# A change to a kernel

A Trainium2 kernel in raw Bass. Each change is traced through the code before it is run; then its result is given, and at the end why.

## The inputs

From the reference program:

~~~python
kernel_name = 'mk_adaln_d2_jaxref_r8_9b8a67'
~~~

The reference program's inputs, by name, type and shape:

~~~text
L0_attn_x: float32 [1, 2048, 128]
L0_attn_A_log: float32 [256, 16]
L0_attn_W_in: float32 [128, 512]
L0_attn_b_in: float32 [512]
L0_attn_conv_w: float32 [256, 1, 3]
L0_attn_conv_b: float32 [256]
L0_attn_W_x: float32 [256, 96]
L0_attn_W_dt: float32 [64, 256]
L0_attn_b_dt: float32 [256]
L0_attn_W_out: float32 [256, 128]
L0_attn_b_out: float32 [128]
L0_ffn_Wg: float32 [8, 128]
L0_ffn_W1: float32 [8, 352, 128]
L0_ffn_W2: float32 [8, 128, 352]
L0_ffn_W3: float32 [8, 352, 128]
L0_c: float32 [1, 128]
L0_wmod: float32 [128, 768]
L1_attn_Wq: float32 [128, 1024]
L1_attn_Wk: float32 [128, 1024]
L1_attn_Wv: float32 [128, 1024]
L1_attn_Wo: float32 [1024, 128]
L1_attn_bo: float32 [128]
L1_attn_P: float32 [32, 64]
L1_ffn_router_w: float32 [8, 128]
L1_ffn_router_b: float32 [8]
L1_ffn_w_gate: float32 [8, 256, 128]
L1_ffn_w_up: float32 [8, 256, 128]
L1_ffn_w_down: float32 [8, 128, 256]
L1_c: float32 [1, 128]
L1_wmod: float32 [128, 768]
~~~

## The kernel

This version passes the check below. Parts that the changes do not touch are left out, as marked.

~~~python
import math
from contextlib import ExitStack
import concourse.bass as bass
from concourse import mybir
F32 = mybir.dt.float32
F32R = mybir.dt.float32r
BF16 = mybir.dt.bfloat16
ALU = mybir.AluOpType
ACT = mybir.ActivationFunctionType
AX = mybir.AxisListType
ds = bass.ds
P = 128
T = 2048
CH = 512
NC = T // CH
TPC = CH // P
NT = T // P
DI = 256
HV = DI // P
NS = 16
RK = 64
KW = 3
NE = 8
H0 = 352
H1 = 256
NH, DH, M = 16, 64, 32
NP = NH // 2
FE = NH * M
LN_EPS = 1e-5
FEAT_EPS = 1e-4
DN = DH ** -0.25
RATIO = M ** -0.5
def hidden_tiles(width):
    return [(j, min(P, width - j)) for j in range(0, width, P)]
def build(nc, a, out):
    top = ExitStack()
    with top:
        def sb(name, shape, dt=F32, on=top):
            return on.enter_context(nc.sbuf_tensor(name, shape, dt))
        live = []
        def sem(name):
            live.append(nc.alloc_semaphore(name))
            return live[-1]
        PS = top.enter_context(nc.psum_tensor("PS", [P, 8 * CH], F32))
        def bank(b, n=1):
            return PS[:, b * CH:(b + n) * CH]
        def product(pe, into, w, v, start=True, stop=True):
            pe.matmul(into, w[0], v[0], start=start, stop=False)
            pe.matmul(into, w[0], v[1], start=False, stop=False)
            return pe.matmul(into, w[1], v[0], start=False, stop=stop)
        x = sb("x", [P, T])
        h = sb("h", [P, T])
        ident = sb("ident", [P, P])
        mean_w = sb("mean_w", [P, P])
        ones = sb("ones", [P, P])
# ... lines 56 to 59 left out
        mod = sb("mod", [P, 2, 6])
# ... lines 61 to 68 left out
        def layernorm(tag, layer, shift_col, scale_col, parts=None):
            ctx = ExitStack()
            with ctx:
# ... lines 72 to 84 left out
                def _(pe):
                    for c in range(NC):
                        pe.matmul(PS[:, c * CH:(c + 1) * CH], mean_w[:], x[:, c * CH:(c + 1) * CH],
                                  start=True, stop=True).then_inc(mean_ready, 1)
                    for c in range(NC):
                        pe.wait_ge(squared, c + 1)
                        pe.matmul(PS[:, (NC + c) * CH:(NC + c + 1) * CH], mean_w[:], sq[:, c * CH:(c + 1) * CH],
                                  start=True, stop=True).then_inc(var_ready, 1)
                @block.vector
                def _(dve):
# ... lines 95 to 102 left out
                    for c in range(NC if parts else 0):
                        tok = slice(c * CH, (c + 1) * CH)
# ... lines 105 to 109 left out
                def _(act):
# ... lines 111 to 118 left out
                    for c in range(NC):
                        act.wait_ge(log_ready, c + 1)
                        act.activation(sq[:, c * CH:(c + 1) * CH], sq[:, c * CH:(c + 1) * CH], ACT.Exp,
                                       scale=-0.5).then_inc(rstd_ready, 1)
                    for c in range(NC):
                        act.wait_ge(normed, c + 1)
                        act.activation(h[:, c * CH:(c + 1) * CH], xc[:, c * CH:(c + 1) * CH], ACT.Identity,
                                       bias=mod[:, layer, shift_col:shift_col + 1],
                                       scale=mod[:, layer, scale_col:scale_col + 1]).then_inc(h_ready, 1)
        def route(tag, layer, den_eps, with_bias, cuts):
            ctx = ExitStack()
            with ctx:
# ... lines 131 to 140 left out
                shifted = sem(f"shifted_{tag}")
# ... lines 142 to 146 left out
                high_ready = sem(f"high_ready_{tag}")
                block = ctx.enter_context(nc.Block())
                @block.tensor
                def _(pe):
                    for t in range(NT):
                        mm = pe.matmul(PS[:, t * NE:(t + 1) * NE], h[:, t * P:(t + 1) * P], wg[:, layer, :],
                                       start=True, stop=True, skip_group_check=True)
                    mm.then_inc(logits_ready, 1)
                    pe.wait_ge(cw_ready, 1)
                    for t in range(NT):
                        mm = pe.transpose(PS[0:NE, (CH + t * P):(CH + (t + 1) * P)], eq[:, t, :], ident[:])
                    mm.then_inc(cwt_psum, 1)
                @block.gpsimd
                def _(pool):
                    for e in range(NE):
                        i = pool.memset(order[:, e:e + 1], float(NE - e))
                    i.then_inc(order_ready, 1)
                    pool.memset(cw_split[:], 0.0).then_inc(order_ready, 1)
                    for k, (whole, high, low, _) in enumerate(cuts):
                        pool.wait_ge(high_ready, k + 1)
                        pool.tensor_tensor(low, whole, high.bitcast(F32), ALU.subtract)
                @block.scalar
                def _(act):
                    for k, (whole, high, _, n) in enumerate(cuts):
                        if k == 3:
                            act.wait_ge(shifted, 1)
                            act.activation(pr[:], lg[:], ACT.Exp).then_inc(exp_ready, 1)
                        act.wait_ge(*n)
                        act.activation(high, whole, ACT.Copy).then_inc(high_ready, 1)
# ... lines 176 to 220 left out
        def experts(tag, width, wgate, wup, wdown, hp, gate_col, layer):
            ctx = ExitStack()
            with ctx:
# ... lines 224 to 241 left out
                high_ready = sem(f"hid_high_ready_{tag}")
# ... lines 243 to 253 left out
                def _(pe):
# ... lines 255 to 263 left out
                    def chunk(c, follows):
# ... lines 265 to 284 left out
                def _(act):
                    act.sem_inc(silu_ready, RG)
                    act.sem_inc(cwb_ready, 1)
                    def high(c, i):
# ... lines 289 to 292 left out
                    def chunk(c, follows):
                        for i, (e, j, o, m) in enumerate(tiles):
                            act.wait_ge(gate_ready, c * NI + i + 1)
                            act.wait_ge(weighed, c * NI + i + 1)
                            act.activation(sg[0:m, i % RH, :], bank(i % RG)[0:m], ACT.Silu).then_inc(silu_ready, 1)
                            if j == 0:
                                act.wait_ge(spread_ready, c * NE + e + 1)
                                act.wait_ge(weighed, c * NI + (RH + i - NJ))
                                act.activation(cwb[:, e % RW, :], bank(BW), ACT.Copy).then_inc(cwb_ready, 1)
                            lagging(i, HIGH_LAG, c, follows, high)
# ... lines 303 to 308 left out
                def _(pool):
                    pool.sem_inc(weighed, RH)
                    with pool.Fori(0, NC) as c:
                        for i, (e, j, o, m) in enumerate(tiles):
                            pool.wait_ge(silu_ready, c * NI + (RG + i + 1))
                            if j == 0:
                                pool.wait_ge(cwb_ready, c * NE + (e + 2))
                            pool.wait_ge(hid_ready, c * NI + i + (RU - RH + 1))
                            pool.tensor_tensor(sw[0:m, i % RH, :], sg[0:m, i % RH, :], cwb[0:m, e % RW, :],
                                               ALU.mult).then_inc(weighed, 1)
                @block.vector
                def _(dve):
                    dve.sem_inc(hid_ready, RU)
                    dve.sem_inc(added, 1)
                    def low(c, i):
# ... lines 324 to 327 left out
                    def add(c):
# ... lines 329 to 332 left out
                    def chunk(c, follows):
                        for i, (e, j, o, m) in enumerate(tiles):
                            dve.wait_ge(up_ready, c * NI + i + 1)
                            dve.wait_ge(weighed, c * NI + (RH + i + 1))
                            if follows or i >= RH:
                                dve.wait_ge(low_ready, c * NI + (i + 1 - RH))
                            dve.tensor_tensor(hid[0:m, i % RH, :], sw[0:m, i % RH, :],
                                              bank(RG + i % RU)[0:m], ALU.mult).then_inc(hid_ready, 1)
                            lagging(i, LOW_LAG, c, follows, low)
                            if i == DOWN_LAG and follows:
                                add(c - 1)
# ... lines 344 to 375 left out
        with blk:
            block = blk.enter_context(nc.Block())
            @block.sync
            def _(sp):
                for dst, src in small_loads:
                    sp.dma_start(dst, src).then_inc(s_load, 16)
# ... lines 382 to 396 left out
            def _(act):
                act.wait_ge(s_load, n_small)
                act.activation(cvec[:], cvec[:], ACT.Silu).then_inc(s_silu_c, 1)
                act.activation(a_neg[:], a_neg[:], ACT.Exp).then_inc(s_silu_c, 1)
            @block.tensor
            def _(pe):
                pe.wait_ge(s_silu_c, 1)
                for l in range(2):
                    for k in range(6):
                        mm = pe.matmul(PS[:, 6 * l + k:6 * l + k + 1], wmod[:, l, k * P:(k + 1) * P],
                                       cvec[:, l:l + 1], start=True, stop=True, skip_group_check=True)
                mm.then_inc(s_mod, 1)
# ... lines 409 to 433 left out
        def scan_inputs():
            ctx = ExitStack()
            with ctx:
# ... lines 437 to 461 left out
                def _(pool):
                    pool.memset(ur[:, :, 0:KW - 1], 0.0).then_inc(pad_ready, 1)
                @block.tensor
                def _(pe):
                    with pe.Fori(0, NC) as c:
# ... lines 467 to 474 left out
                        for j in range(HV):
                            pe.wait_ge(u_ready, c * HV + (HV + j + 1))
                            mm = pe.matmul(bank(4)[0:RK + 2 * NS], w_x[:, j, :], u[:, j, ds(c * CH, CH)],
# ... lines 478 to 519 left out
                def _(dve):
# ... lines 521 to 551 left out
                    for j in range(HV):
                        dve.wait_ge(soft_ln, j + 1)
                        dve.tensor_tensor(delta[:, j, :], delta[:, j, :], vmax[:, j, :], ALU.add).then_inc(delta_ready, 1)
                        dve.wait_ge(delta_ready, j + 1)
                        dve.tensor_tensor(u[:, j, :], u[:, j, :], delta[:, j, :], ALU.mult)
        def scan():
            ctx = ExitStack()
            with ctx:
                RB, RC, RP = 2, 4, 4
# ... lines 561 to 568 left out
                ob = sb("ob", [P, CH], on=ctx)
# ... lines 570 to 585 left out
                B_BANK, C_BANK, Y_BANK, O_BANK = 0, 2, 4, 6
                @block.tensor
                def _(pe):
                    pe.sem_inc(y_added, RP)
                    def add_y(c, n):
# ... lines 591 to 593 left out
                        for j in range(HV):
                            mm = pe.matmul(bank(Y_BANK + j), ident[:], prod[:, n % RP, j, :],
                                           start=(n == 0), stop=(n == NS - 1))
                        mm.then_inc(y_added, 1)
                    def project(c):
                        pe.wait_ge(yg_ready, c + 2)
                        pe.wait_ge(ob_ready, c + 1)
                        for j in range(HV):
                            mm = pe.matmul(bank(O_BANK), w_out[:, j, :], yg[:, j, :],
                                           start=(j == 0), stop=(j == HV - 1))
                        mm.then_inc(o_ready, 1)
                    def chunk(c, follows):
# ... lines 606 to 625 left out
                def _(act):
                    act.sem_inc(cs_ready, RB)
                    act.sem_inc(ob_ready, 1)
                    def project_out(c):
                        act.wait_ge(x_added, c + 1)
                        act.wait_ge(o_ready, c + 1)
                        act.activation(ob[:], bank(O_BANK), ACT.Identity, bias=ga_b[:],
                                       scale=mod[:, 0, 2:3]).then_inc(ob_ready, 1)
                    def chunk(c, follows):
                        if follows:
                            act.wait_ge(da_ready, c * NS * HV)
                        act.activation(dl[:], delta[:, :, ds(c * CH, CH)], ACT.Copy).then_inc(dl_ready, 1)
                        act.wait_ge(dl_ready, c + 1)
                        for n in range(NS):
                            act.wait_ge(st_ready, (c * NS + n) * HV + HV)
                            for j in range(HV):
                                act.activation(da[:, n % RB, j, :], dl[:, j, :], ACT.Exp,
                                               scale=a_neg[:, j, n:n + 1]).then_inc(da_ready, 1)
                            act.wait_ge(c_spread, c * NS + (n + 1))
                            act.wait_ge(prod_ready, c * NS + (n + NS - RC + 1))
                            act.activation(cs[:, n % RC, :],
                                           bank(C_BANK + n % RB), ACT.Copy).then_inc(cs_ready, 1)
# ... lines 648 to 654 left out
                def _(pool):
# ... lines 656 to 658 left out
                    pool.sem_inc(prod_ready, NS)
                    with pool.Fori(0, NC) as c:
                        for n in range(NS):
# ... lines 662 to 664 left out
                            pool.tensor_tensor(prod[:, n % RP], st[:, n],
                                               cs[:, n % RC, :].unsqueeze(1).broadcast_to([P, HV, CH]),
                                               ALU.mult).then_inc(prod_ready, 1)
                @block.vector
                def _(dve):
                    dve.sem_inc(db_ready, RB)
                    dve.sem_inc(st_ready, RB * HV)
                    dve.sem_inc(yg_ready, 1)
                    dve.sem_inc(x_added, 1)
                    dve.wait_ge(st_zero, 1)
                    def gate_y(c):
                        dve.wait_ge(y_added, c * NS + (RP + NS))
                        dve.tensor_tensor(yg[:], bank(Y_BANK, 2).rearrange("p (j t) -> p j t", j=HV),
                                          rg[:, :, ds(c * CH, CH)], ALU.mult).then_inc(yg_ready, 1)
                    def add_x(c):
                        dve.wait_ge(ob_ready, c + 2)
                        dve.tensor_tensor(x[:, ds(c * CH, CH)], x[:, ds(c * CH, CH)], ob[:],
                                          ALU.add).then_inc(x_added, 1)
                    def chunk(c, follows):
                        for n in range(NS):
                            dve.wait_ge(b_spread, c * NS + (n + 1))
                            dve.wait_ge(st_ready, (c * NS + n) * HV + HV)
                            dve.tensor_tensor(db[:, n % RB], u[:, :, ds(c * CH, CH)],
                                              bank(B_BANK + n % RB).unsqueeze(1).broadcast_to([P, HV, CH]),
                                              ALU.mult).then_inc(db_ready, 1)
                            dve.wait_ge(db_ready, c * NS + (RB + n + 1))
                            dve.wait_ge(prod_ready, c * NS + (n + 1))
                            for j in range(HV):
                                dve.wait_ge(da_ready, (c * NS + n) * HV + (j + 1))
                                dve.tensor_tensor_scan(st[:, n, j, :], da[:, n % RB, j, :], db[:, n % RB, j, :],
                                                       initial=st[:, n, j, CH - 1:CH],
                                                       op0=ALU.mult, op1=ALU.add).then_inc(st_ready, 1)
                            if n == YG_AT and follows:
                                gate_y(c - 1)
                            if n == X_AT and follows:
                                add_x(c - 1)
                    chunk(0, False)
                    with dve.Fori(1, NC) as c:
                        chunk(c, True)
                    gate_y(NC - 1)
                    add_x(NC - 1)
# ... lines 706 to 709 left out
        def expert_weights(on, layer, width):
# ... lines 711 to 713 left out
            high = [sb(f"{w.name}_high", list(w.shape), F32R, on=on) for w in whole]
            low = [sb(f"{w.name}_low", list(w.shape), F32R, on=on) for w in whole]
            return nj, whole, high, low
        def expert_pieces(nj, whole, high, low, width, loaded):
            cuts = []
            for e in range(0, NE, 2):
                for k, unit in enumerate((width, width, nj)):
                    span = slice(e * unit, (e + 2) * unit)
                    cuts.append((whole[k][:, span], high[k][:, span], low[k][:, span], loaded(e, k)))
            return cuts
        eb = ExitStack()
# ... lines 725 to 727 left out
        ld = ExitStack()
        with ld:
            block = ld.enter_context(nc.Block())
            @block.gpsimd
            def _(pool):
                for e in range(NE):
                    i = pool.memset(whole0[2][H0 - full:P, (e + 1) * nj0 - 1, :], 0.0)
                i.then_inc(s_pad0, 1)
            @block.sync
            def _(sp):
                for e in range(0, NE, 2):
                    span = slice(e * H0, (e + 2) * H0)
                    sp.dma_start(whole0[0][:, span], a["w1_0"][:, span]).then_inc(s_w0[e // 2][0], 16)
                    sp.dma_start(whole0[1][:, span], a["w3_0"][:, span]).then_inc(s_w0[e // 2][1], 16)
                    for f in (e, e + 1):
                        sp.dma_start(whole0[2][:, f * nj0:(f + 1) * nj0 - 1, :],
                                     a["w2_0"][f, 0:full, :].rearrange("(j p) d -> p j d", p=P)
                                     ).then_inc(s_w0[e // 2][2], 16)
                        sp.dma_start(whole0[2][0:H0 - full, (f + 1) * nj0 - 1, :],
                                     a["w2_0"][f, full:H0, :]).then_inc(s_w0[e // 2][2], 16)
        layernorm("f0", 0, 3, 4, hp0)
        route("f0", 0, 1e-20, False, expert_pieces(
            nj0, whole0, high0, low0, H0, lambda e, k: (s_w0[e // 2][k], 64 if k == 2 else 16)))
        experts("f0", H0, *[(high0[k], low0[k]) for k in range(3)], hp0, 5, 0)
        eb.close()
        nc.clear_and_free_semaphores(live)
# ... lines 754 to 811 stand in the diff
        fk = sb("fk", [P, NT, FE], on=fb)
        fq = sb("fq", [P, NT, FE], on=fb)
        kmax = sb("kmax", [P, NT], on=fb)
        def heads(v):
            return v.rearrange("p (h m) -> p h m", m=M)
        def wide_m(v):
            return v.unsqueeze(2).broadcast_to([P, NH, M])
# ... lines 819 to 931 stand in the diff
                km_row = sem("km_row")
                km_b = sem("km_b")
                kneg = sem("kneg")
                k_exp = sem("k_exp")
# ... lines 936 to 942 stand in the diff
                cwo_psum = sem("cwo_psum")
                block = ctx.enter_context(nc.Block())
# ... lines 945 to 950 stand in the diff
                    dve.wait_ge(km_t, 1)
                    dve.tensor_reduce(km[0:1, 1:2], PS[0:1, 0:P], axis=AX.X, op=ALU.max).then_inc(km_row, 1)
                    dve.wait_ge(km_b, 1)
                    dve.tensor_scalar(km[:, 2:3], PS[:, CH:CH + 1], -1.0, None, ALU.mult).then_inc(kneg, 1)
                    with dve.Fori(0, NT) as t:
# ... lines 956 to 963 stand in the diff
                        for i in range(2):
                            o = (p % 2) * 2 * M + i * M
                            dve.tensor_copy(ctxt[i * DH:(i + 1) * DH, p, o:o + M],
                                            PS[i * DH:(i + 1) * DH,
                                               4 * CH + p * 2 * M + i * M:4 * CH + p * 2 * M + (i + 1) * M]
                                            ).then_inc(ctxt_ready, 1)
                @block.scalar
                def _(act):
                    act.wait_ge(kneg, 1)
                    with act.Fori(0, NT) as t:
                        k = fk[:, ds(t, 1), :].rearrange("p a f -> p (a f)")
# ... lines 975 to 980 stand in the diff
                def _(pe):
                    pe.wait_ge(k_step, 1)
                    pe.transpose(PS[0:1, 0:P], km[:, 0:1], ident[:]).then_inc(km_t, 1)
                    pe.wait_ge(km_row, 1)
# ... lines 985 to 998 stand in the diff
                        mm = pe.matmul(PS[:, 5 * CH + g * P:5 * CH + (g + 1) * P], ctxt[:, p, :], wo[:, p, :],
                                       start=(p % 2 == 0), stop=(p % 2 == 1), skip_group_check=True)
                    mm.then_inc(cwo_psum, 1)
        ksum = sb("ksum", [P, FE], on=fb)
        cwo = sb("cwo", [P, FE // P, P], on=fb)
        def attend():
            ctx = ExitStack()
            with ctx:
                G = FE // P
                qk = sb("qk", [P, 2, FE], on=ctx)
                den = sb("den", [P, 2, 2, NH], on=ctx)
                qs = sb("qs", [P, 2, FE], on=ctx)
                qt = sb("qt", [P, G, CH], on=ctx)
                ob = sb("ob1", [P, CH], on=ctx)
                qk_ready = sem("qk_ready")
                den_step = sem("den_step")
                qs_ready = sem("qs_ready")
                qt_psum = sem("qt_psum")
                qt_ready = sem("qt_ready")
                o1_ready = sem("o1_ready")
                ob1_ready = sem("ob1_ready")
                x1_added = sem("x1_added")
                block = ctx.enter_context(nc.Block())
                @block.gpsimd
                def _(pool):
                    pool.sem_inc(qk_ready, 2)
                    with pool.Fori(0, NC) as c:
                        for t in range(TPC):
                            q = fq[:, ds(c * TPC + t, 1), :].rearrange("p a f -> p (a f)")
                            pool.wait_ge(qs_ready, c * TPC + (t + 1))
                            pool.tensor_tensor(qk[:, t % 2, :], q, ksum[:], ALU.mult).then_inc(qk_ready, 1)
                @block.vector
# ... lines 1031 to 1037 stand in the diff
                            dve.tensor_reduce(den[:, r, 0, :], heads(qk[:, r, :]), axis=AX.X,
                                              op=ALU.add).then_inc(den_step, 1)
                            dve.wait_ge(den_step, 2 * (c * TPC) + (2 * t + 1))
                            dve.reciprocal(den[:, r, 1, :], den[:, r, 0, :]).then_inc(den_step, 1)
                            dve.wait_ge(den_step, 2 * (c * TPC) + (2 * t + 2))
                            dve.wait_ge(qt_psum, c * TPC + (t + 1))
# ... lines 1044 to 1052 stand in the diff
                    with pe.Fori(0, NC) as c:
                        for t in range(TPC):
                            r = t % 2
                            pe.wait_ge(qs_ready, c * TPC + (t + 3))
                            pe.wait_ge(qt_ready, c * TPC + (t + 1))
                            for g in range(G):
                                mm = pe.transpose(PS[:, r * CH + g * P:r * CH + (g + 1) * P],
                                                  qs[:, r, g * P:(g + 1) * P], ident[:])
                            mm.then_inc(qt_psum, 1)
                        pe.wait_ge(qt_ready, c * TPC + (TPC + 2))
                        pe.wait_ge(ob1_ready, c + 1)
                        for g in range(G):
                            mm = pe.matmul(bank(2), cwo[:, g, :], qt[:, g, :], start=(g == 0), stop=(g == G - 1))
                        mm.then_inc(o1_ready, 1)
                @block.scalar
                def _(act):
                    act.sem_inc(qt_ready, 2)
                    act.sem_inc(ob1_ready, 1)
                    with act.Fori(0, NC) as c:
                        for t in range(TPC):
                            r = t % 2
                            act.wait_ge(qt_psum, c * TPC + (t + 3))
                            act.activation(qt[:, :, t * P:(t + 1) * P],
                                           bank(r).rearrange("p (g t) -> p g t", g=G), ACT.Copy).then_inc(qt_ready, 1)
                        act.wait_ge(o1_ready, c + 1)
                        act.wait_ge(x1_added, c + 1)
                        act.activation(ob[:], bank(2), ACT.Identity, bias=ga_bo[:],
                                       scale=mod[:, 1, 2:3]).then_inc(ob1_ready, 1)
# ... lines 1081 to 1084 left out
        tb.close()
        wb = ExitStack()
# ... lines 1087 to 1089 left out
        ld = ExitStack()
        with ld:
            block = ld.enter_context(nc.Block())
            @block.sync
            def _(sp):
                sp.dma_start(whole1[0][:], a["w1_1"]).then_inc(s_w1[0], 16)
                sp.dma_start(whole1[1][:], a["w3_1"]).then_inc(s_w1[1], 16)
                sp.dma_start(whole1[2][:], a["w2_1"].rearrange("(j p) d -> p j d", p=P)).then_inc(s_w1[2], 16)
# ... lines 1098 to 1102 left out
        fin = ExitStack()
        with fin:
            block = fin.enter_context(nc.Block())
            @block.sync
            def _(sp):
                sp.dma_start(out, x[:]).then_inc(s_out, 16)
                sp.wait_ge(s_out, 16)
def kernel(**inputs):
# ... lines 1111 to 1118 left out
    arrays = {
        "x": lay(i["L0_attn_x"][0].T),
        "c": lay(np.concatenate([i["L0_c"], i["L1_c"]], axis=0).T),
# ... lines 1122 to 1150 left out
~~~

## The check

Each version is built for the chip and then run in the instruction-level simulator with its race detector on. The run must end, and the outputs must be finite and agree with the reference within bounds. A version can fail by a data race, a semaphore race, a deadlock, NaN or inf, wrong values, a read of memory that it has not written, or a refusal by the build. The simulator fills memory that was never written with NaN and refuses most reads of bytes that still belong to an earlier tile.

## Change 1, to the kernel above

~~~diff
--- before.py
+++ after.py
@@ -754,58 +754,75 @@
         nc.all_engine_barrier()
         live.clear()
         tb = ExitStack()
-        wq = sb("wq", [P, NH * DH], on=tb)
-        wk = sb("wk", [P, NH * DH], on=tb)
         wv = sb("wv", [P, NH * DH], on=tb)
         wo = sb("wo", [P, NP, P], on=tb)
-        wqt = sb("wqt", [P, NP, P], on=tb)
-        wkt = sb("wkt", [P, NP, P], on=tb)
         bo = sb("bo", [P, 1], on=tb)
-        pt2 = sb("pt2", [P, 2 * M], on=tb)
-        wqp = sb("wqp", [P, FE], on=tb)
-        wkp = sb("wkp", [P, FE], on=tb)
-        pair_ones = sb("pair_ones", [P, 2], on=tb)
         ga_bo = sb("ga_bo", [P, 1], on=tb)
-        attn_loads = [(wq[:], a["wq"]), (wk[:], a["wk"]), (wv[:], a["wv"]), (bo[:], a["bo"]),
-                      (wo[:], a["wo"].rearrange("(j p) d -> p j d", p=P)),
-                      (wqt[:], a["wqt"].rearrange("(j p) d -> p j d", p=P)),
-                      (wkt[:], a["wkt"].rearrange("(j p) d -> p j d", p=P)),
-                      (pt2[0:DH, 0:M], a["pt"]), (pt2[DH:P, M:2 * M], a["pt"])]
-        s_wa = sem("s_wa")
-        zero_ready = sem("zero_ready")
-        feat_w_ready = sem("feat_w_ready")
-        ld = ExitStack()
-        with ld:
-            block = ld.enter_context(nc.Block())
-            @block.sync
-            def _(sp):
-                sp.wait_ge(zero_ready, 1)
-                for dst, src in attn_loads:
-                    sp.dma_start(dst, src).then_inc(s_wa, 16)
-            @block.gpsimd
-            def _(pool):
-                pool.memset(pt2[:], 0.0).then_inc(zero_ready, 1)
-                pool.memset(pair_ones[:], 0.0).then_inc(zero_ready, 1)
-                pool.wait_ge(zero_ready, 2)
-                pool.memset(pair_ones[0:DH, 0:1], 1.0)
-                pool.memset(pair_ones[DH:P, 1:2], 1.0)
-            @block.tensor
-            def _(pe):
-                pe.wait_ge(s_wa, 16 * len(attn_loads))
-                for b, wt in enumerate((wqt, wkt)):
-                    for p in range(NP):
-                        mm = pe.matmul(PS[:, b * CH + p * 2 * M:b * CH + (p + 1) * 2 * M], wt[:, p, :], pt2[:],
-                                       start=True, stop=True, skip_group_check=True)
-                    mm.then_inc(feat_w_ready, 1)
-            @block.scalar
-            def _(act):
-                for b, w in enumerate((wqp, wkp)):
-                    act.wait_ge(feat_w_ready, b + 1)
-                    act.activation(w[:], bank(b), ACT.Copy, scale=DN)
-            @block.vector
-            def _(dve):
-                dve.wait_ge(s_wa, 16 * len(attn_loads))
-                dve.tensor_tensor(ga_bo[:], mod[:, 1, 2:3], bo[:], ALU.mult)
+        wq2, wk2, wqp2, wkp2 = ([sb(f"{n}_{k}", [P, m], F32R, on=tb) for k in ("high", "low")]
+                                for n, m in (("wq", NH * DH), ("wk", NH * DH), ("wqp", FE), ("wkp", FE)))
+        def attention_weights():
+            ctx = ExitStack()
+            with ctx:
+                wq = sb("wq", [P, NH * DH], on=ctx)
+                wk = sb("wk", [P, NH * DH], on=ctx)
+                wqt = sb("wqt", [P, NP, P], on=ctx)
+                wkt = sb("wkt", [P, NP, P], on=ctx)
+                pt2 = sb("pt2", [P, 2 * M], on=ctx)
+                wp = sb("wp", [P, 2, FE], on=ctx)
+                zero_ready = sem("zero_ready")
+                pt_loaded = sem("pt_loaded")
+                t_loaded = [sem(f"wt_loaded_{k}") for k in "kq"]
+                w_loaded = [sem(f"w_loaded_{k}") for k in "kq"]
+                rest_loaded = sem("rest_loaded")
+                wp_psum = sem("wp_psum")
+                wp_ready = sem("wp_ready")
+                wp_high = sem("wp_high")
+                high_ready = sem("w_high_ready")
+                block = ctx.enter_context(nc.Block())
+                @block.sync
+                def _(sp):
+                    sp.wait_ge(zero_ready, 1)
+                    sp.dma_start(pt2[0:DH, 0:M], a["pt"]).then_inc(pt_loaded, 16)
+                    sp.dma_start(pt2[DH:P, M:2 * M], a["pt"]).then_inc(pt_loaded, 16)
+                    for k, (t, n) in enumerate(((wkt, "wkt"), (wqt, "wqt"))):
+                        sp.dma_start(t[:], a[n].rearrange("(j p) d -> p j d", p=P)).then_inc(t_loaded[k], 16)
+                    for k, (t, n) in enumerate(((wk, "wk"), (wq, "wq"))):
+                        sp.dma_start(t[:], a[n]).then_inc(w_loaded[k], 16)
+                    sp.dma_start(bo[:], a["bo"]).then_inc(rest_loaded, 16)
+                    sp.dma_start(wv[:], a["wv"]).then_inc(rest_loaded, 16)
+                    sp.dma_start(wo[:], a["wo"].rearrange("(j p) d -> p j d", p=P)).then_inc(rest_loaded, 16)
+                @block.tensor
+                def _(pe):
+                    pe.wait_ge(pt_loaded, 32)
+                    for b, wt in enumerate((wkt, wqt)):
+                        pe.wait_ge(t_loaded[b], 16)
+                        for p in range(NP):
+                            mm = pe.matmul(PS[:, b * CH + p * 2 * M:b * CH + (p + 1) * 2 * M], wt[:, p, :], pt2[:],
+                                           start=True, stop=True, skip_group_check=True)
+                        mm.then_inc(wp_psum, 1)
+                @block.scalar
+                def _(act):
+                    for b, (w, w2) in enumerate(((wk, wk2), (wq, wq2))):
+                        act.wait_ge(wp_psum, b + 1)
+                        act.activation(wp[:, b, :], bank(b), ACT.Copy, scale=DN).then_inc(wp_ready, 1)
+                        act.wait_ge(w_loaded[b], 16)
+                        act.activation(w2[0][:], w[:], ACT.Copy).then_inc(high_ready, 1)
+                @block.gpsimd
+                def _(pool):
+                    pool.memset(pt2[:], 0.0).then_inc(zero_ready, 1)
+                    for b, (w, w2) in enumerate(((wk, wk2), (wq, wq2))):
+                        pool.wait_ge(high_ready, b + 1)
+                        pool.tensor_tensor(w2[1][:], w[:], w2[0][:].bitcast(F32), ALU.subtract)
+                @block.vector
+                def _(dve):
+                    for b, w2 in enumerate((wkp2, wqp2)):
+                        dve.wait_ge(wp_ready, b + 1)
+                        dve.tensor_copy(w2[0][:], wp[:, b, :]).then_inc(wp_high, 1)
+                        dve.wait_ge(wp_high, b + 1)
+                        dve.tensor_tensor(w2[1][:], wp[:, b, :], w2[0][:].bitcast(F32), ALU.subtract)
+                    dve.wait_ge(rest_loaded, 48)
+                    dve.tensor_tensor(ga_bo[:], mod[:, 1, 2:3], bo[:], ALU.mult)
+        attention_weights()
         layernorm("a1", 1, 0, 1)
         fb = ExitStack()
         hx = sb("hx", [P, NT, P], on=fb)
@@ -819,113 +836,125 @@
         def features():
             ctx = ExitStack()
             with ctx:
-                hs = sb("hs", [P, CH], on=ctx)
-                sq = sb("sq", [P, 2, NP, CH], on=ctx)
-                dg = sb("dg", [P, 2, 2, NH], on=ctx)
+                HS = 2
+                hs = sb("hs", [P, HS, CH], on=ctx)
+                hs_high = sb("hs_high", [P, HS, CH], F32R, on=ctx)
+                hs_low = sb("hs_low", [P, HS, CH], F32R, on=ctx)
+                sq = sb("sq", [P, 2, NH, DH], on=ctx)
+                half = sb("half", [P, 2, NH, DH // 2], on=ctx)
+                dg = sb("dg", [P, 2, NH], on=ctx)
                 mq = sb("mq", [P, 2, NH], on=ctx)
-                bq = sb("bq", [P, 2, NH], on=ctx)
+                hs_copied = sem("hs_copied")
                 hs_ready = sem("hs_ready")
-                proj_ready = sem("proj_ready")
-                sq_ready = sem("sq_ready")
-                dd_ready = sem("dd_ready")
-                dg_ready = sem("dg_ready")
-                dg_read = sem("dg_read")
-                k_read = sem("k_read")
                 hx_psum = sem("hx_psum")
                 hx_ready = sem("hx_ready")
+                dd_ready = [sem(f"dd_ready_{k}") for k in "kq"]
+                proj_ready = [sem(f"proj_ready_{k}") for k in "kq"]
+                sq_ready = [sem(f"sq_ready_{k}") for k in "kq"]
+                half_ready = [sem(f"half_ready_{k}") for k in "kq"]
+                dg_ready = [sem(f"dg_ready_{k}") for k in "kq"]
                 q_max = sem("q_max")
                 q_bias = sem("q_bias")
-                q_shift = sem("q_shift")
+                shifted = [sem(f"shifted_{k}") for k in "kq"]
                 q_exp = sem("q_exp")
                 block = ctx.enter_context(nc.Block())
-                OPS = 2 * NP
+                DD, PR, HX = (0, 3), (1, 4), 6
+                weights = ((wkp2, wk2), (wqp2, wq2))
+                @block.tensor
+                def _(pe):
+                    def tile(c, g, t):
+                        k1 = c * TPC + t
+                        tok = slice(t * P, (t + 1) * P)
+                        stat = [v[:, g, tok] for v in (hs_high, hs_low)]
+                        for s, (wd, wp) in enumerate(weights):
+                            if s == 0:
+                                pe.wait_ge(hs_ready, c + 1)
+                            pe.wait_ge(shifted[s], k1 + 1)
+                            product(pe, bank(DD[s]), stat, [w[:] for w in wd]).then_inc(dd_ready[s], 1)
+                            pe.wait_ge(sq_ready[s], k1 + 1)
+                            for b in range(2):
+                                mm = product(pe, bank(PR[s] + b), stat, [w[:, b * CH:(b + 1) * CH] for w in wp])
+                            mm.then_inc(proj_ready[s], 1)
+                        pe.wait_ge(hx_ready, k1 + 1)
+                        pe.transpose(PS[:, HX * CH:HX * CH + P], hs[:, g, tok], ident[:]).then_inc(hx_psum, 1)
+                    with pe.Fori(0, NC, HS) as c:
+                        for g in range(HS):
+                            for t in range(TPC):
+                                tile(c + g, g, t)
+                @block.scalar
+                def _(act):
+                    for k in sq_ready:
+                        act.sem_inc(k, 1)
+                    act.sem_inc(hx_ready, 1)
+                    with act.Fori(0, NC) as c:
+                        for t in range(TPC):
+                            k1 = c * TPC + t
+                            for s in range(2):
+                                act.wait_ge(half_ready[s], k1 + 1)
+                                act.wait_ge(proj_ready[s], k1 + 1)
+                                act.activation(sq[:, s].rearrange("p h e -> p (h e)"), bank(PR[s], 2), ACT.Square,
+                                               scale=DN * math.sqrt(0.5)).then_inc(sq_ready[s], 1)
+                            act.wait_ge(hx_psum, k1 + 1)
+                            act.activation(hx[:, ds(k1, 1), :].rearrange("p a d -> p (a d)"),
+                                           PS[:, HX * CH:HX * CH + P], ACT.Copy).then_inc(hx_ready, 1)
+                            act.wait_ge(shifted[1], k1 + 2)
+                            q = fq[:, ds(k1, 1), :].rearrange("p a f -> p (a f)")
+                            act.activation(q, q, ACT.Exp)
+                @block.gpsimd
+                def _(pool):
+                    for k in half_ready:
+                        pool.sem_inc(k, 1)
+                    with pool.Fori(0, NT) as t:
+                        for s in range(2):
+                            pool.wait_ge(sq_ready[s], t + 2)
+                            pool.wait_ge(dg_ready[s], t + 1)
+                            pool.tensor_tensor(half[:, s], sq[:, s, :, 0:DH // 2], sq[:, s, :, DH // 2:DH],
+                                               ALU.add).then_inc(half_ready[s], 1)
                 @block.vector
                 def _(dve):
-                    dve.sem_inc(k_read, 2)
-                    dve.sem_inc(q_shift, 2)
-                    with dve.Fori(0, NC) as c:
-                        dve.wait_ge(dd_ready, c * TPC + 1)
-                        dve.tensor_copy(hs[:], h[:, ds(c * CH, CH)]).then_inc(hs_ready, 1)
-                        for t in range(TPC):
-                            r = t % 2
-                            dve.wait_ge(dd_ready, c * TPC + (t + 2))
-                            dve.wait_ge(dg_read, c * TPC + (t + 2))
-                            dve.tensor_reduce(kmax[:, ds(c * TPC + t, 1)], bank(2 + r), axis=AX.X, op=ALU.max)
-                            dve.tensor_tensor(fk[:, ds(c * TPC + t, 1), :].rearrange("p a (h m) -> p (a h) m", m=M),
-                                              heads(bank(2 + r)), wide_m(dg[:, r, 0, :]),
-                                              ALU.subtract).then_inc(k_read, 1)
-                            dve.tensor_reduce(mq[:, r, :], heads(bank(4 + r)), axis=AX.X,
-                                              op=ALU.max).then_inc(q_max, 1)
-                            dve.wait_ge(q_max, c * TPC + (t + 1))
-                            dve.tensor_tensor(bq[:, r, :], mq[:, r, :], dg[:, r, 1, :], ALU.add).then_inc(q_bias, 1)
-                            dve.wait_ge(q_bias, c * TPC + (t + 1))
-                            dve.tensor_tensor(fq[:, ds(c * TPC + t, 1), :].rearrange("p a (h m) -> p (a h) m", m=M),
-                                              heads(bank(4 + r)), wide_m(bq[:, r, :]),
-                                              ALU.subtract).then_inc(q_shift, 1)
-                @block.tensor
-                def _(pe):
-                    pe.sem_inc(dd_ready, 1)
-                    with pe.Fori(0, NC) as c:
-                        for i in range(OPS):
-                            w = (wk, wq)[i // NP]
-                            p = i % NP
-                            pe.wait_ge(sq_ready, c * OPS + (i + 1))
-                            pe.matmul(bank(i % 2), w[:, p * P:(p + 1) * P], h[:, ds(c * CH, CH)],
-                                      start=True, stop=True).then_inc(proj_ready, 1)
-                        pe.wait_ge(hs_ready, c + 1)
-                        pe.wait_ge(sq_ready, c * OPS + (OPS + 2))
-                        for t in range(TPC):
-                            r = t % 2
-                            tok = slice(t * P, (t + 1) * P)
-                            pe.wait_ge(dg_read, c * TPC + (t + 1))
-                            for s in range(2):
-                                for p in range(NP):
-                                    col = 6 * CH + s * NH + 2 * p
-                                    mm = pe.matmul(PS[:, col:col + 2], sq[:, s, p, tok], pair_ones[:],
-                                                   start=True, stop=True, skip_group_check=True)
-                            mm.then_inc(dg_ready, 1)
-                            pe.wait_ge(hx_ready, c * TPC + (t + 1))
-                            pe.transpose(PS[:, 7 * CH:7 * CH + P], hs[:, tok],
-                                         ident[:]).then_inc(hx_psum, 1)
-                            pe.wait_ge(k_read, c * TPC + (t + 1))
-                            pe.matmul(bank(2 + r), hs[:, tok], wkp[:], start=True, stop=True)
-                            pe.wait_ge(q_shift, c * TPC + (t + 1))
-                            pe.matmul(bank(4 + r), hs[:, tok], wqp[:], start=True, stop=True).then_inc(dd_ready, 1)
-                @block.scalar
-                def _(act):
-                    act.sem_inc(sq_ready, 2)
-                    act.sem_inc(dg_read, 1)
-                    act.sem_inc(hx_ready, 1)
-                    with act.Fori(0, NC) as c:
-                        for i in range(OPS):
-                            act.wait_ge(proj_ready, c * OPS + (i + 1))
-                            act.activation(sq[:, i // NP, i % NP, :], bank(i % 2), ACT.Square,
-                                           scale=DN * math.sqrt(0.5)).then_inc(sq_ready, 1)
-                        for t in range(TPC):
-                            r = t % 2
-                            act.wait_ge(dg_ready, c * TPC + (t + 1))
-                            act.wait_ge(q_shift, c * TPC + (t + 1))
-                            act.activation(dg[:, r].rearrange("p s h -> p (s h)"),
-                                           PS[:, 6 * CH:6 * CH + 2 * NH],
-                                           ACT.Copy).then_inc(dg_read, 1)
-                            act.wait_ge(hx_psum, c * TPC + (t + 1))
-                            act.activation(hx[:, ds(c * TPC + t, 1), :].rearrange("p a d -> p (a d)"),
-                                           PS[:, 7 * CH:7 * CH + P],
-                                           ACT.Copy).then_inc(hx_ready, 1)
-                    with act.Fori(0, NT) as t:
-                        act.wait_ge(q_shift, t + 3)
-                        q = fq[:, ds(t, 1), :].rearrange("p a f -> p (a f)")
-                        act.activation(q, q, ACT.Exp).then_inc(q_exp, 1)
-                @block.gpsimd
-                def _(pool):
-                    for t in range(NT):
-                        pool.wait_ge(q_exp, t + 1)
-                        pool.tensor_scalar(fq[:, t, :], fq[:, t, :], FEAT_EPS, RATIO, ALU.add, ALU.mult)
+                    for k in (*shifted, *dg_ready):
+                        dve.sem_inc(k, 1)
+                    def take(c, g):
+                        dve.tensor_copy(hs[:, g, :], h[:, ds(c * CH, CH)]).then_inc(hs_copied, 1)
+                        dve.tensor_copy(hs_high[:, g, :], h[:, ds(c * CH, CH)]).then_inc(hs_copied, 1)
+                        dve.wait_ge(hs_copied, 2 * c + 2)
+                        dve.tensor_tensor(hs_low[:, g, :], hs[:, g, :], hs_high[:, g, :].bitcast(F32),
+                                          ALU.subtract).then_inc(hs_ready, 1)
+                    def tile(k1):
+                        dve.wait_ge(dd_ready[0], k1 + 1)
+                        dve.tensor_reduce(kmax[:, ds(k1, 1)], bank(DD[0]), axis=AX.X, op=ALU.max)
+                        dve.wait_ge(dd_ready[1], k1 + 1)
+                        dve.tensor_reduce(mq[:, 0, :], heads(bank(DD[1])), axis=AX.X, op=ALU.max).then_inc(q_max, 1)
+                        dve.wait_ge(half_ready[0], k1 + 2)
+                        dve.tensor_reduce(dg[:, 0, :], half[:, 0], axis=AX.X, op=ALU.add).then_inc(dg_ready[0], 1)
+                        dve.wait_ge(dg_ready[0], k1 + 2)
+                        dve.tensor_tensor(fk[:, ds(k1, 1), :].rearrange("p a (h m) -> p (a h) m", m=M),
+                                          heads(bank(DD[0])), wide_m(dg[:, 0, :]), ALU.subtract).then_inc(shifted[0], 1)
+                        dve.wait_ge(half_ready[1], k1 + 2)
+                        dve.tensor_reduce(dg[:, 1, :], half[:, 1], axis=AX.X, op=ALU.add).then_inc(dg_ready[1], 1)
+                        dve.wait_ge(dg_ready[1], k1 + 2)
+                        dve.wait_ge(q_max, k1 + 1)
+                        dve.tensor_tensor(mq[:, 1, :], mq[:, 0, :], dg[:, 1, :], ALU.add).then_inc(q_bias, 1)
+                        dve.wait_ge(q_bias, k1 + 1)
+                        dve.tensor_tensor(fq[:, ds(k1, 1), :].rearrange("p a (h m) -> p (a h) m", m=M),
+                                          heads(bank(DD[1])), wide_m(mq[:, 1, :]), ALU.subtract).then_inc(shifted[1], 1)
+                    take(0, 0)
+                    with dve.Fori(0, NC - HS, HS) as c:
+                        for g in range(HS):
+                            take(c + (g + 1), (g + 1) % HS)
+                            for t in range(TPC):
+                                tile((c + g) * TPC + t)
+                    take(NC - 1, 1)
+                    for t in range(TPC * HS):
+                        tile((NC - HS) * TPC + t)
         def context():
             ctx = ExitStack()
             with ctx:
                 km = sb("km", [P, 4], on=ctx)
                 gt = sb("gt", [P, FE], on=ctx)
+                kacc = sb("kacc", [P, FE], on=ctx)
+                kacc_step = sem("kacc_step")
+                ks_psum = sem("ks_psum")
                 ctxt = sb("ctxt", [P, NP, P], on=ctx)
                 k_step = sem("k_step")
                 km_t = sem("km_t")
@@ -936,7 +965,6 @@
                 fk_ready = sem("fk_ready")
                 gt_psum = sem("gt_psum")
                 gt_ready = sem("gt_ready")
-                ks_ready = sem("ks_ready")
                 ctx_psum = sem("ctx_psum")
                 ctxt_ready = sem("ctxt_ready")
                 ctxt_zero = sem("ctxt_zero")
@@ -945,6 +973,12 @@
                 @block.gpsimd
                 def _(pool):
                     pool.memset(ctxt[:], 0.0).then_inc(ctxt_zero, 1)
+                    pool.memset(kacc[:], 0.0).then_inc(kacc_step, 1)
+                    with pool.Fori(0, NT) as t:
+                        pool.wait_ge(kacc_step, t + 1)
+                        pool.wait_ge(fk_ready, t + 1)
+                        pool.tensor_tensor(kacc[:], kacc[:], fk[:, ds(t, 1), :].rearrange("p a f -> p (a f)"),
+                                           ALU.add).then_inc(kacc_step, 1)
                 @block.vector
                 def _(dve):
                     dve.tensor_reduce(km[:, 0:1], kmax[:], axis=AX.X, op=ALU.max).then_inc(k_step, 1)
@@ -956,8 +990,9 @@
                         dve.wait_ge(k_exp, t + 1)
                         k = fk[:, ds(t, 1), :].rearrange("p a f -> p (a f)")
                         dve.tensor_scalar(k, k, FEAT_EPS, RATIO, ALU.add, ALU.mult).then_inc(fk_ready, 1)
-                    dve.wait_ge(gt_psum, 1)
-                    dve.tensor_copy(ksum[:], bank(3)).then_inc(ks_ready, 1)
+                    with dve.Fori(0, NT) as t:
+                        q = fq[:, ds(t, 1), :].rearrange("p a f -> p (a f)")
+                        dve.tensor_scalar(q, q, FEAT_EPS, RATIO, ALU.add, ALU.mult)
                     dve.wait_ge(ctxt_zero, 1)
                     dve.wait_ge(ctx_psum, NP)
                     for p in range(NP):
@@ -975,6 +1010,8 @@
                         act.activation(k, k, ACT.Exp, bias=km[:, 2:3]).then_inc(k_exp, 1)
                     act.wait_ge(gt_psum, 1)
                     act.activation(gt[:], bank(2), ACT.Copy).then_inc(gt_ready, 1)
+                    act.wait_ge(ks_psum, 1)
+                    act.activation(ksum[:], bank(3), ACT.Copy)
                     act.wait_ge(cwo_psum, 1)
                     act.activation(cwo[:].rearrange("p g d -> p (g d)"), bank(5), ACT.Copy)
                 @block.tensor
@@ -985,14 +1022,15 @@
                     pe.matmul(PS[:, CH:CH + 1], ones[0:1, :], km[0:1, 1:2], start=True, stop=True).then_inc(km_b, 1)
                     for t in range(NT):
                         pe.wait_ge(fk_ready, t + 1)
-                        pe.matmul(bank(2), hx[:, t, :], fk[:, t, :], start=(t == 0), stop=(t == NT - 1))
-                        mm = pe.matmul(bank(3), ones[:], fk[:, t, :], start=(t == 0), stop=(t == NT - 1))
+                        mm = pe.matmul(bank(2), hx[:, t, :], fk[:, t, :], start=(t == 0), stop=(t == NT - 1))
                     mm.then_inc(gt_psum, 1)
                     pe.wait_ge(gt_ready, 1)
                     for p in range(NP):
                         pe.matmul(PS[:, 4 * CH + p * 2 * M:4 * CH + (p + 1) * 2 * M], wv[:, p * P:(p + 1) * P],
                                   gt[:, p * 2 * M:(p + 1) * 2 * M], start=True, stop=True,
                                   skip_group_check=True).then_inc(ctx_psum, 1)
+                    pe.wait_ge(kacc_step, NT + 1)
+                    pe.matmul(bank(3), ones[:], kacc[:], start=True, stop=True).then_inc(ks_psum, 1)
                     pe.wait_ge(ctxt_ready, 2 * NP)
                     for p in range(NP):
                         g = p // 2
@@ -1031,7 +1069,11 @@
                 def _(dve):
                     dve.sem_inc(qs_ready, 2)
                     dve.sem_inc(x1_added, 1)
-                    with dve.Fori(0, NC) as c:
+                    def add_x(c):
+                        dve.wait_ge(ob1_ready, c + 2)
+                        dve.tensor_tensor(x[:, ds(c * CH, CH)], x[:, ds(c * CH, CH)], ob[:],
+                                          ALU.add).then_inc(x1_added, 1)
+                    def chunk(c, follows):
                         for t in range(TPC):
                             r = t % 2
                             dve.wait_ge(qk_ready, c * TPC + (t + 3))
@@ -1044,9 +1086,12 @@
                             dve.tensor_tensor(heads(qs[:, r, :]),
                                               fq[:, ds(c * TPC + t, 1), :].rearrange("p a (h m) -> p (a h) m", m=M),
                                               wide_m(den[:, r, 1, :]), ALU.mult).then_inc(qs_ready, 1)
-                        dve.wait_ge(ob1_ready, c + 2)
-                        dve.tensor_tensor(x[:, ds(c * CH, CH)], x[:, ds(c * CH, CH)], ob[:],
-                                          ALU.add).then_inc(x1_added, 1)
+                            if t == 1 and follows:
+                                add_x(c - 1)
+                    chunk(0, False)
+                    with dve.Fori(1, NC) as c:
+                        chunk(c, True)
+                    add_x(NC - 1)
                 @block.tensor
                 def _(pe):
                     pe.sem_inc(qt_psum, 2)
~~~

### Trace

1. Hunks in order.
 - Weights: wq, wk and their transposes move into a closing context. New F32R pairs wq2, wk2, wqp2, wkp2; staging wp; split semaphores for pt, transposes, whole weights and the rest.
 - features(): hs, hs_high, hs_low with HS=2 slots; sq [P,2,NH,DH]; half, dg, mq. Banks DD=(0,3), PR=(1,4) two banks each, HX=6. All five engine programs are rewritten.
 - context(): kacc sum on Pool, bank 3 now one matmul, ksum copy moved to ScalarE, fq scaling moved to VectorE.
 - attend(): add_x of chunk c-1 delayed to t==1 of chunk c.

2. attention_weights. `pool.memset(pt2[:], 0.0).then_inc(zero_ready, 1)` precedes both pt2 DMAs, which the SP engine issues after waiting for it. PE waits `pt_loaded, 32`, the full total of two DMAs, then each t_loaded at 16. rest_loaded totals 3*16=48, the waited value. Bank b is read by ScalarE after wp_psum b+1, while PE may write the other bank, so there is no bank collision. VectorE waits wp_ready before copying and wp_high before reading the high half; Pool waits high_ready, whose increment follows the w_loaded wait. GpSimd touches only SBUF. No fault here.

3. Space. tb holds about 4+4 KiB (wv, wo) plus 24 KiB of pairs. features adds 12 (hs trio) + 8 (sq) + 4 (half) KiB. With hx 8, fk 32, fq 32, x 8, h 8 the sum is near 140 KiB, far below 208 KiB.

4. features, PE against the readers of PSUM. The first dd product waits `shifted[s], k1 + 1`, met by the initial 1. At k1=5 it needs 6, meaning tile 4's subtract has completed; kmax's read of bank 0 precedes that subtract on VectorE. PR banks wait `sq_ready[s], k1 + 1`, so the square of tile k1-1 is complete. Bank 6 waits hx_ready. Each bank has one outside reader at a time.

5. sq, half, dg. ScalarE waits half_ready[s] k1+1 before rewriting sq; Pool waits sq_ready t+2 and dg_ready t+1 before rewriting half; VectorE waits half_ready k1+2 before reducing. For k1=0 the values are 1, 2, 1, 2, consistent with the initial 1s. Is dg[:,0] rewritten while the previous fk subtract reads it? The next tile's dd_ready[0] follows PE's wait on shifted[0], so it is ordered. mq[:,0] is freed by q_bias and mq[:,1] by shifted[1] through dd_ready[1]. Same-engine reads after writes wait on dg_ready, q_max, q_bias.

6. Progress. ScalarE's `act.wait_ge(shifted[1], k1 + 2)` needs VectorE's tile k1, which needs both halves, hence both squares of k1; ScalarE has issued those earlier. PE's transpose of k1 needs hx_ready k1+1, given by the previous copy. No cycle.

7. hs slots. VectorE's order with NC=4, HS=2: take(0) slot 0; the loop runs for c=0 only: take(1) slot 1, tiles 0..3, take(2) slot 0, tiles 4..7; then take(3) slot 1, tiles 8..15. take starts with no wait: `dve.tensor_copy(hs[:, g, :], h[:, ds(c * CH, CH)])`. Does something order take(2) after every PE read of slot 0?
 The readers for tile 3 are, in PE order: dd products and proj products on hs_high and hs_low, then `pe.transpose(PS[:, HX * CH:HX * CH + P], hs[:, g, tok], ident[:]).then_inc(hx_psum, 1)` on hs[:, 0, 384:512].

8. The hs_high and hs_low reads. Tile 3 on VectorE waits `half_ready[1], 5`. Pool gives that after sq_ready[1] >= 5; ScalarE gives that after proj_ready[1] >= 4; PE gives that on the last proj matmul of tile 3. The Trainium skill states that matmuls complete in program order, so every high and low read of slot 0 is over before take(2). Those two buffers are safe.

9. The hs read. The transpose of tile 3 is issued after the matmul that sets proj_ready[1] to 4, so the chain of step 8 stops one instruction short. Its own increment is hx_psum, waited only by ScalarE (`act.wait_ge(hx_psum, k1 + 1)`), after both squares of tile 3. What follows on ScalarE is hx_ready, waited only by PE, and the q Exp with no increment. VectorE's waits in tile 3 are dd_ready[0] 4, dd_ready[1] 4, half_ready[0] 5, dg_ready[0] 5, half_ready[1] 5, dg_ready[1] 5, q_max 4 and q_bias 4. None lies after the transpose.
 The first VectorE wait that would imply it is dd_ready[0] >= 5, from tile 4's product issued after the transpose; that wait stands in tile(4), behind take(2). So the write of hs[:, 0, :] and the transpose's read of its last 128 columns have no order. The removed code had this edge: `dve.wait_ge(dd_ready, c * TPC + 1)` before its copy, with the dd_ready matmul after the transpose.

10. Can timing hide it? In time the transpose usually runs during ScalarE's square, Pool's add and the VectorE work, since hx_ready 4 comes before tile 3's squares. The data may therefore be right, but nothing enforces it, and a detector that works from semaphore edges reports it. take(3) into slot 1 against the transpose of tile 7 repeats the pattern.

11. context. kacc_step is 1 after the memset, and Pool waits t+1 each trip and fk_ready t+1; PE waits NT+1=17 before the ones matmul into bank 3. ScalarE waits ks_psum. VectorE's fq scaling follows features' block, and attend reads fq in a later block. Consistent.

12. attend. add_x(c-1) waits ob1_ready c+1, reached when ScalarE has written ob for chunk c-1. ScalarE's next ob waits x1_added c+1, given by this add. At c=1, t=1, PE's projection of chunk 0 needs only chunk 0's transposes, so there is no cycle. The tail add_x(3) waits 5, the final count.

13. Ranking. Weights, context and attend hold up, and no operand looks refused. The one fault is the unguarded overwrite of hs slot 0 by take(2) against the transpose of tile 3, missing on every schedule as an ordering edge. The expected first failure is a data race in SBUF; the remaining chance of passing rests on the detector judging by actual overlap in time.

Verdict before the run: it fails with a data race (chance of passing: 14 in 100).

### Result

The version failed with a data race.

~~~text
RaceCondition: Single-core race (core 0)
WRITE(hs) without proper synchronization with prior op READ(hs) which is PE instruction #1352, but this WRITE is only synchronized with PE instructions through #1351.
Prior Instruction I-4226 :  PE Matmult wait:S[hx_ready]>=R[PE_tmp_4201] out=[dt.float32@PS_set+3072:[[4096, 128], [1, 128]]] in=[dt.float32@ident_set:[[128, 128], [1, 128]], dt.float32@hs_set+384:[[1024, 128], [1, 128]]] start_tensor_calc=True stop_tensor_calc=True is_transpose=True tile_size=(128, 128) tile_position=(0, 0)  update:S[hx_psum]++1
Current Instruction I-4625 : DVE TensorCopy out=[dt.float32@hs_set:[[1024, 128], [1, 512]]] in=[dt.float32@h_set:R[DVE_tmp_4632][[2048, 128], [1, 512]]]  update:S[hs_copied]++1
~~~

## Trying a fix

Step 9 named it: DVE TensorCopy I-4625 is the `hs` write in `take`; PE Matmult I-4226, instruction #1352, is the transpose signalling `hx_psum`. DVE is synchronized only through #1351. Waiting for `hx_psum` in `tile(k1)` covers both `take(2)` and `take(3)`.

~~~diff
--- before.py
+++ after.py
@@ -939,4 +939,5 @@
                         dve.tensor_tensor(fq[:, ds(k1, 1), :].rearrange("p a (h m) -> p (a h) m", m=M),
                                           heads(bank(DD[1])), wide_m(mq[:, 1, :]), ALU.subtract).then_inc(shifted[1], 1)
+                        dve.wait_ge(hx_psum, k1 + 1)
                     take(0, 0)
                     with dve.Fori(0, NC - HS, HS) as c:
~~~

`hx_psum` starts at 0 and gains one per transpose, so `k1 + 1` covers tile `k1`; the last tile waits for 16, the total. That transpose needs nothing later from VectorE, so no cycle arises. The next increment follows `hx_ready`, after the counted one, so no semaphore race. The remaining risk is a fault hidden further on, in `context` or `attend`, or a numeric bound. Chance of passing: 84 in 100.

The patched version passed the check.

The patched version was not run on a chip. The wait cures the fault: it puts each refill behind the slot's last transpose. Between other tiles it adds no order, since the next tile's wait on `dd_ready[0]` already implies it. It gives up one overlap: the `hs_high` copy in `take` now waits too, though the transpose reads only `hs`. A wait in `take` is another place to mend.

## Why change 1 failed

The rule is the message's: a write needs a semaphore chain from another engine's earlier read, or from a later instruction of that engine that completes after it. An increment on an instruction ahead of the last reader does not supply it. Before the change, VectorE's wait on `dd_ready` before each refill supplied that chain.

On a chip the edge is equally absent, but the transpose must outlast a square, a Pool add and VectorE work to be harmed; likely rare, not run.

The trace in hindsight. The forecast of a data race was right. Step 9 decided it: the chain "stops one instruction short", and it named the tile, the slot and the last 128 columns. Of the deciding steps, 8 and 9 hold. Step 1 miscounts: `features()` holds four engine programs (PE, ScalarE, Pool, VectorE), not five; nothing in the verdict rests on it. The result settles the doubt of step 10: the checker reports the missing semaphore order. The similar pair there, `take(3)` against the transpose of tile 7, is not named by the message; the patched version covers it too, through `hx_psum` 8. It leaves the lines judged clean in steps 2, 11 and 12 untouched.

To carry over. When a change removes a wait before a buffer is refilled and relies on waits elsewhere, find the last reader of that buffer in its engine's program order and check that the refill waits, directly or through other engines, for an increment on it or on a later instruction of that engine that completes after it. A wait from which no chain leads to the refill, such as ScalarE's wait on `hx_psum` in change 1, does not count.
